# A change to a kernel

A Trainium2 kernel in raw Bass. Each change is traced through the code before it is run; then its result is given, and at the end why.

## The inputs

From the reference program:

~~~python
kernel_name = 'mk_seq_postln_d2_jaxref_r8_1fc8ea'
~~~

The reference program's inputs, by name, type and shape:

~~~text
L0_attn_x: float32 [4, 512, 128]
L0_attn_wq: float32 [16, 64, 128]
L0_attn_wk: float32 [16, 64, 128]
L0_attn_wv: float32 [16, 64, 128]
L0_attn_wo: float32 [128, 1024]
L0_ffn_Wg: float32 [128, 8]
L0_ffn_W1: float32 [8, 128, 256]
L0_ffn_W2: float32 [8, 256, 128]
L1_attn_norm_weight: float32 [128]
L1_attn_Wk: float32 [64, 128]
L1_attn_Wv: float32 [128, 128]
L1_attn_Wq: float32 [64, 128]
L1_attn_eta: float32 [64]
L1_attn_Wout: float32 [128, 128]
L1_ffn_rw1: float32 [128, 128]
L1_ffn_rb1: float32 [128]
L1_ffn_rw2: float32 [128, 8]
L1_ffn_rb2: float32 [8]
L1_ffn_we1: float32 [8, 128, 512]
L1_ffn_be1: float32 [8, 512]
L1_ffn_we2: float32 [8, 512, 128]
L1_ffn_be2: float32 [8, 128]
~~~

## The kernel

This version passes the check below. Parts that the changes do not touch are left out, as marked.

~~~python
import concourse.bass as bass
from concourse import mybir
from contextlib import ExitStack
def seq_postln_kernel(nc, ins, out, scratch):
    f32 = mybir.dt.float32
    u32 = mybir.dt.uint32
    ALU = mybir.AluOpType
    ACT = mybir.ActivationFunctionType
    AX = mybir.AxisListType
    ds = bass.ds
    B, S, D, H, E_DIM = 4, 512, 128, 16, 64
    P = 128
# ... lines 13 to 19 stand in the diff
    EPS_LN, EPS_RMS, ETA_MIN = 1e-5, 1e-6, 1e-6
    CH = 16
    NCH = S // CH
    NU = CH + 3
    NR = 2 * NU
# ... lines 25 to 31 left out
    with ExitStack() as ctx:
        def sb(name, shape, dt=f32, scope=ctx):
            return scope.enter_context(nc.sbuf_tensor(name, shape, dt))
        def sem(name):
            return ctx.enter_context(nc.semaphore(name))
        ident = sb("ident", [P, P])
        x_rows = sb("x_rows", [P, NT, D])
        xT = sb("xT", [P, B * S])
        norm_rows = sb("norm_rows", [P, ST, D])
        seqT = sb("seqT", [P, S])
        bn = sb("bn", [P, ST, 6])
        mv = sb("mv", [P, ST, 2])
        var_eps = sb("var_eps", [P, ST])
        rstd = sb("rstd", [P, ST])
        neg_half = sb("neg_half", [P, ST])
        iota8 = sb("iota8", [P, EX])
        logits = sb("logits", [P, NT, EX])
# ... lines 49 to 52 left out
        gate = sb("gate", [P, NT, EX])
        gate_sum = sb("gate_sum", [P, NT])
        wg = sb("wg", [P, EX])
        w1 = sb("w1", [P, 2, F2])
        w2 = sb("w2", [P, 2, F2 // P, D])
# ... lines 58 to 77 stand in the diff
            wvT1 = sb("wvT1", [P, D], scope=A)
            woutT = sb("woutT", [P, D], scope=A)
            norm_w = sb("norm_w", [P, 1], scope=A)
            eta = sb("eta", [P, F], scope=A)
            eta_col = sb("eta_col", [F, 1], scope=A)
# ... lines 83 to 141 left out
        with ExitStack() as A:
# ... lines 143 to 146 left out
            h1T = sb("h1T", [P, S], scope=A)
            rw1 = sb("rw1", [P, D], scope=A)
            rw2 = sb("rw2", [P, EX], scope=A)
            rb1 = sb("rb1", [P, 1], scope=A)
            rb2 = sb("rb2", [P, EX], scope=A)
# ... lines 152 to 158 stand in the diff
            sem, "exp_done recip_done probs_done transposed probsT_kept".split())
        heads_done, heads_kept, y_pair_done, y_kept, chain = map(
            sem, "heads_done heads_kept y_pair_done y_kept chain".split())
        consts_set, var_made, rstd_made, rows_normed, rows_T, seqT_kept, xT_stored, rows_stored = map(
            sem, "consts_set var_made rstd_made rows_normed rows_T seqT_kept xT_stored rows_stored".split())
        logits_done, logits_kept, shifted, gate_exp, gate_made = map(
            sem, "logits_done logits_kept shifted gate_exp gate_made".split())
        mem_loaded, kv_done, k_low, k_exped, kv_kept, q_done, q_kept, kv_sent, T_kept, T_staged, gram_done, gram_kept = map(
            sem, "mem_loaded kv_done k_low k_exped kv_kept q_done q_kept kv_sent T_kept T_staged gram_done gram_kept".split())
# ... lines 168 to 171 left out
        partial_made, slope_ready, rescaled, rho_made, rho_out, rho_kept, mem_scaled, pe_seen, wT_done, wT_kept = map(
# ... lines 173 to 178 left out
        memT_done, memT_kept, mw_done, mw_kept, mo_done, mo_kept = map(
            sem, "memT_done memT_kept mw_done mw_kept mo_done mo_kept".split())
        d_loaded, h1_done, h1_kept, gate_b_staged, gateT_done, gateT_kept, be_done, be_kept, stored, rms_var, rms_normed = map(
            sem, "d_loaded h1_done h1_kept gate_b_staged gateT_done gateT_kept be_done be_kept stored rms_var rms_normed".split())
        class Mixture:
            def __init__(self, n, width, func, w1_d, w2_d):
                self.tiles, self.func, self.w1_d, self.w2_d, self.width = width // P, func, w1_d, w2_d, width
                self.got = [sem(f"mix{n}_weights0"), sem(f"mix{n}_weights1")]
                self.h_done, self.h_kept = sem(f"mix{n}_h_done"), sem(f"mix{n}_h_kept")
                self.y_done, self.y_kept = sem(f"mix{n}_y_done"), sem(f"mix{n}_y_kept")
        mix1 = Mixture(1, F1, ACT.Relu, ins["W1"], ins["W2"])
# ... lines 190 to 197 stand in the diff
            def __init__(self, eng, counter):
                self.eng, self.counter, self.base, self.n = eng, counter, 0, 0
            def __call__(self, instruction):
# ... lines 201 to 207 stand in the diff
            return (c // 2 + 1) * GROUP_IN
        def now_tab(half):
            return tab[0:B, :] if half else now[:, :]
# ... lines 211 to 219 stand in the diff
                    for slot in range(2):
                        sp.wait_ge(m.y_done, ep * MIX_UNITS + (slot * B + 1))
                        sp.dma_start(w1[:, slot, 0:m.width],
                                     m.w1_d[:, ds(ep * 2 + slot, 1), :].rearrange("p e f -> p (e f)")).then_inc(m.got[slot], 16)
                        sp.dma_start(w2[:, slot, 0:m.tiles, :],
                                     m.w2_d[:, ds(ep * 2 + slot, 1), :, :].rearrange("p e a d -> p (e a) d")).then_inc(m.got[slot], 16)
            sp.sem_inc(mix1.y_done, FREE)
            mixture_weights(mix1)
            sp.wait_ge(mix1.y_done, EX * B + FREE)
# ... lines 229 to 240 left out
            for b in range(B):
                rows = slice(b * NCH, (b + 1) * NCH)
# ... lines 243 to 252 left out
            for c in range(NCH):
# ... lines 254 to 264 left out
                for dst, src in ((gg_rows[0:CH, half, :, :], "g"), (gg_rows[CH:2 * CH, half, :, :], "gm"),
                                 (vv_rows[0:CH, half, :, :], "vt")):
                    steps = scratch[src].rearrange("(b c j) f -> c j b f", b=B, j=CH)[c, :, :, :]
                    sp.dma_start(dst, steps).then_inc(rep_in[half], 16)
            sp.wait_ge(mo_kept, B)
            for dst, src in ((be1T[:, :, :], "be1T"), (be2[:, :], "be2"), (rw1[:, :], "rw1"), (rw2[:, :], "rw2"),
                             (rb1[:, :], "rb1"), (rb2[:, :], "rb2")):
                sp.dma_start(dst, ins[src]).then_inc(d_loaded, 16)
            sp.sem_inc(mix2.y_done, FREE)
            mixture_weights(mix2)
            sp.wait_ge(rows_stored, 4 * B + 1)
            sp.dma_start(out, x_rows[:, :, :]).then_inc(stored, 16)
# ... lines 277 to 287 stand in the diff
                pool.tensor_tensor(rstd[:, :], var_eps[:, :], neg_half[:, :], ALU.pow).then_inc(rstd_made, 1)
                pool.wait_ge(rows_normed, n * B + b + 1)
# ... lines 290 to 309 stand in the diff
                pool.tensor_tensor(rstd[:, :], var_eps[:, :], neg_half[:, :], ALU.pow).then_inc(rstd_made, 1)
                pool.wait_ge(T_kept, b + 1)
                pool.sem_inc(pool_seen, 1)
                pool.tensor_copy(kg_all[:, 0:NCH, ds(b, 1), :].rearrange("p c b j -> p (c b) j"),
                                 kg_b[:, :, :, :].rearrange("p c a j -> p c (a j)"))
                pool.tensor_copy(vT_all[:, :, ds(b, 1), 0:CH].rearrange("p c b j -> p (c b) j"),
                                 vT_b[:, :].rearrange("p (c j) -> p c j", j=CH)).then_inc(T_staged, 1)
            pool.memset(kg_all[:, NCH:NCH + 1, :, :], 0.0).then_inc(T_staged, 1)
# ... lines 318 to 321 left out
            with pool.Fori(0, B) as b:
                pool.wait_ge(gate_made, 2)
                pool.wait_ge(gateT_done, b + 1)
                pool.sem_inc(pool_seen, 1)
                pool.tensor_copy(gate_b[:, :, :], gate[:, ds(b * ST, ST), :]).then_inc(gate_b_staged, 1)
            with pool.Fori(0, B) as b:
                norm_sequence(3, b, None)
        @block.tensor
        def _(pe):
            def transpose_rows(src, bank, n, b):
# ... lines 332 to 412 stand in the diff
                    for j in range(MIX_UNITS + 1):
                        slot, nb = divmod(j, B)
                        if j < MIX_UNITS:
                            if nb == 0:
                                pe.wait_ge(m.got[slot], ep * 32 + 32)
                            for ft in range(m.tiles):
                                n = j * m.tiles + ft
                                pe.wait_ge(m.h_kept, ep * (MIX_UNITS * m.tiles) + n + 1)
                                pe.matmul(banks[n % H_BANKS][:, :], w1[:, slot, ft * P:(ft + 1) * P],
                                          xT[:, nb * S:(nb + 1) * S], start=True, stop=True).then_inc(m.h_done, 1)
                        if j >= 1:
                            slot = (j - 1) // B
                            pe.wait_ge(m.h_kept, ep * (MIX_UNITS * m.tiles) + (j * m.tiles + H_BANKS))
                            pe.wait_ge(m.y_kept, ep * MIX_UNITS + j)
                            for st in range(ST):
                                for ft in range(m.tiles):
                                    y = pe.matmul(banks[4 + (j - 1) % 2][:, st * D:(st + 1) * D],
                                                  hidden[:, (j - 1) % 2, ft, st * P:(st + 1) * P], w2[:, slot, ft, :],
                                                  start=(ft == 0), stop=(ft == m.tiles - 1))
                            y.then_inc(m.y_done, 1)
            pe.wait_ge(xT_stored, B + 1)
            mixture(mix1)
            pe.wait_ge(mem_loaded, 7 * 16)
# ... lines 436 to 442 stand in the diff
                for st in range(ST):
                    m = pe.matmul(pv_bank[:, st * D:(st + 1) * D], seqT[:, st * P:(st + 1) * P], wvT1[:, :], start=True,
                                  stop=True)
                m.then_inc(kv_done, 1)
                pe.matmul(t_bank[0][0:F, :], wqT[:, :], seqT[:, :], start=True, stop=True)
                pe.matmul(t_bank[1][0:F, :], wkT[:, :], seqT[:, :], start=True, stop=True)
                pe.matmul(banks[2][:, :], wvT1[:, :], seqT[:, :], start=True, stop=True).then_inc(q_done, 1)
                pe.wait_ge(T_kept, b + 1)
                pe.wait_ge(gram_kept, b + 1)
# ... lines 452 to 553 left out
            for b in range(B):
                for st in range(ST):
                    i = b * ST + st
                    m = pe.matmul(banks[b][:, st * D:(st + 1) * D], qT[:, i * P:(i + 1) * P], mw[:, b, :], start=True,
                                  stop=True)
                m.then_inc(mo_done, 1)
            pe.wait_ge(d_loaded, 6 * 16)
# ... lines 561 to 567 stand in the diff
                    m = pe.matmul(pv_bank[:, st * EX:(st + 1) * EX], h1T[:, st * P:(st + 1) * P], rw2[:, :], start=True,
                                  stop=True)
                m.then_inc(logits_done, 1)
                pe.wait_ge(logits_kept, B + b + 1)
            with pe.Fori(0, B) as b:
                pe.wait_ge(gate_b_staged, b + 1)
                for st in range(ST):
                    m = pe.transpose(proj_bank[0:EX, st * P:(st + 1) * P], gate_b[:, st, :], ident[:, :])
                m.then_inc(gateT_done, 1)
                pe.wait_ge(gateT_kept, b + 1)
                for st in range(ST):
                    m = pe.matmul(pv_bank[:, st * D:(st + 1) * D], gateT[:, st, :], be2[:, :], start=True, stop=True)
                m.then_inc(be_done, 1)
                pe.wait_ge(be_kept, b + 1)
            pe.wait_ge(xT_stored, 2 * B + 1)
            mixture(mix2)
        @block.vector
        def _(dve):
            link = Chain(dve, chain)
            def norm_sequence(n, b):
                rows = x_rows[:, ds(b * ST, ST), :]
                for st in range(ST):
                    i = dve.bn_stats(bn[:, st, :], x_rows[:, ds(b * ST + st, 1), :].rearrange("p a d -> p (a d)"))
                link(i)
                dve.sem_inc(dve_seen, 1)
                for st in range(ST):
                    i = dve.bn_aggr(mv[:, st, :], bn[:, st, :])
                link(i)
                dve.tensor_scalar(var_eps[:, :], mv[:, :, 1], EPS_LN, None, ALU.add).then_inc(var_made, 1)
                dve.wait_ge(rows_stored, n * B + b + 1)
                dve.wait_ge(rows_T, n * B + b + 1 if n < 3 else 3 * B + 1)
                dve.wait_ge(rstd_made, rstds(n, b))
                for st in range(ST):
                    i = dve.tensor_scalar(norm_rows[:, st, :],
                                          x_rows[:, ds(b * ST + st, 1), :].rearrange("p a d -> p (a d)"), mv[:, st, 0:1],
# ... lines 603 to 609 stand in the diff
                link(i)
                for t in range(NT):
                    i = dve.max_index(top_i[:, t, :], top8[:, t, :], logits[:, t, :])
                link(i)
                dve.tensor_tensor(gate[:, :, :], logits[:, :, :], top8[:, :, 0:1].to_broadcast([P, NT, EX]),
                                  ALU.subtract).then_inc(shifted, 1)
# ... lines 616 to 628 left out
            def mixture(m):
                with dve.Fori(0, EX // 2) as ep:
                    for j in range(MIX_UNITS):
                        slot, nb = divmod(j, B)
                        dve.wait_ge(m.y_done, ep * MIX_UNITS + j + FREE + 1)
                        dve.wait_ge(m.y_kept, ep * MIX_UNITS + max(j - 3, 0) + 2)
                        for st in range(ST):
                            i = nb * ST + st
                            y = dve.scalar_tensor_tensor(out=x_rows[:, i, :], in0=banks[4 + j % 2][:, st * D:(st + 1) * D],
# ... lines 638 to 688 stand in the diff
            dve.wait_ge(rows_stored, B + 1)
            dve.sem_inc(mix1.y_kept, 2)
            mixture(mix1)
            dve.wait_ge(mix1.y_kept, EX * B + 2)
            base = 2 * B + link.n
# ... lines 694 to 709 left out
            base = base + link.n
            L1 = 10
            with dve.Fori(0, B) as b:
# ... lines 713 to 715 left out
                for st in range(ST):
                    i = dve.tensor_tensor_reduce(out=junk[:, st, :], in0=norm_rows[:, st, :], in1=norm_rows[:, st, :],
                                                  scale=1.0, scalar=0.0, op0=ALU.mult, op1=ALU.add,
                                                  accum_out=ms[:, st:st + 1])
# ... lines 720 to 762 left out
            base = base + B * L1
# ... lines 764 to 823 left out
            base = base + link.n
# ... lines 825 to 828 left out
            done = 0
# ... lines 830 to 959 left out
            for b in range(B):
                dve.wait_ge(mo_done, b + 1)
                dst = flat(x_rows[:, b * ST:(b + 1) * ST, :])
# ... lines 963 to 973 left out
            base = base + 2 * B + link.n
            dve.wait_ge(rows_stored, 3 * B + 1)
            with dve.Fori(0, B) as b:
                dve.wait_ge(be_done, b + 1)
                dst = flat(x_rows[:, ds(b * ST, ST), :])
# ... lines 979 to 983 left out
            dve.wait_ge(mix2.y_kept, EX * B + 2)
# ... lines 985 to 988 left out
        def _(act):
            def keep_logits(n, b):
                act.wait_ge(logits_done, n * B + b + 2)
                act.sem_inc(act_seen, 1)
# ... lines 993 to 1028 stand in the diff
                act.preload_act_table(m.func)
                act.sem_inc(m.h_kept, 4)
                with act.Fori(0, EX // 2) as ep:
                    for j in range(MIX_UNITS):
                        slot = j // B
                        for ft in range(m.tiles):
# ... lines 1035 to 1038 left out
                            if m is mix2:
                                act.sem_inc(act_seen, 1)
                                act.activation(hidden[:, j % 2, ft, :], banks[n % 4][:, :], m.func,
                                               bias=be1T[:, ds(ep * 2 + slot, 1), ft:ft + 1].rearrange("p a d -> p (a d)"))\
# ... lines 1043 to 1061 left out
            for c in range(NCH):
# ... lines 1063 to 1077 left out
                for t in range(CH):
                    act.wait_ge(y_made, n0 + t + 1)
                    act.activation(w[:, :, t:t + 1], level[:, 2 * t + 1:2 * t + 2].unsqueeze(1).to_broadcast([B, 2, 1]), ACT.Sqrt,
                                   bias=y[:, t:t + 1], scale=-1.0).then_inc(w_made, 1)
                    if t < CH - 1:
# ... lines 1083 to 1087 left out
                        act.activation(tau[:, t + 1:t + 2], w[:, 0, t:t + 1], ACT.Sqrt, bias=partial[:, new:new + 1],
                                       scale=slope[:, half, t, new:new + 1]).then_inc(tau_made, 1)
# ... lines 1090 to 1123 left out
            act.activation(wT[:, :], banks[3][0:2 * CH, 0:B], ACT.Copy).then_inc(wT_kept, 1)
# ... lines 1125 to 1127 left out
                rows_times_w(b, NCH, 1)
            act.wait_ge(mem_added, NCH)
            act.activation(flat(mem[:, :, :]), banks[4][0:F, :], ACT.Copy).then_inc(mem_made, 1)
            act.wait_ge(rho_out, NCH)
            act.activation(rho_rep[:, :], banks[2][0:F, 0:B], ACT.Copy).then_inc(rho_kept, 1)
            act.preload_act_table(ACT.Silu)
            act.wait_ge(d_loaded, 6 * 16)
            with act.Fori(0, B) as b:
                act.wait_ge(xT_stored, B + b + 1)
                act.wait_ge(logits_done, B + b + 1)
                act.wait_ge(rows_T, 2 * B + b + 2)
                act.activation(seqT[:, :], y_bank[:, :], ACT.Copy).then_inc(seqT_kept, 1)
                act.wait_ge(h1_done, b + 1)
                act.activation(h1T[:, :], proj_bank[:, :], ACT.Silu, bias=rb1[:, 0:1]).then_inc(h1_kept, 1)
                keep_logits(1, b)
            act.wait_ge(shifted, 2)
            act.activation(gate[:, :, :], gate[:, :, :], ACT.Exp).then_inc(gate_exp, 1)
            with act.Fori(0, B) as b:
                act.wait_ge(gateT_done, b + 2)
                act.activation(flat(gateT[:, :, :]), proj_bank[0:EX, :], ACT.Copy).then_inc(gateT_kept, 1)
            mixture(mix2)
_OUT = (128, 16, 128)
def kernel(**inputs):
# ... lines 1151 to 1155 left out
    P = 128
    x = g["L0_attn_x"].reshape(2048, P)
    laid = {
        "ident": np.eye(P, dtype=np.float32),
        "mask": np.concatenate([np.zeros((P, 3 * P), np.float32),
                                np.where(np.triu(np.ones((P, P), bool), 1), np.float32(-8e9), np.float32(0))], 1),
# ... lines 1162 to 1169 stand in the diff
        "W1": g["L0_ffn_W1"].transpose(1, 0, 2),
        "W2": g["L0_ffn_W2"].reshape(8, 2, P, P).transpose(2, 0, 1, 3),
        "wkT": g["L1_attn_Wk"].T,
        "wqT": g["L1_attn_Wq"].T,
        "wvT1": g["L1_attn_Wv"].T,
# ... lines 1175 to 1188 left out
    arrays, ins = {}, {}
    for name, a in laid.items():
        a = np.ascontiguousarray(a)
        arrays["in_" + name] = a
        ins[name] = nc.dram_tensor("in_" + name, a.shape, mb.dt.from_np(a.dtype), kind="ExternalInput").ap()
# ... lines 1194 to 1201 left out
~~~

## The check

Each version is built for the chip and then run in the instruction-level simulator with its race detector on. The run must end, and the outputs must be finite and agree with the reference within bounds. A version can fail by a data race, a semaphore race, a deadlock, NaN or inf, wrong values, a read of memory that it has not written, or a refusal by the build. The simulator fills memory that was never written with NaN and refuses most reads of bytes that still belong to an earlier tile.

## Change 1, to the kernel above

~~~diff
--- before.py
+++ after.py
@@ -13,7 +13,11 @@
     ST = S // P
     NT = B * ST
     HP = H // 2
-    UNITS = 2 * ST
+    STEPS = B * HP * ST
+    TILE_OF = (3, 2, 1, 0)
+    T_LAG, PV_LAG, Y_LAG = 3, 4, 8
+    SLOTS = 5
+    ROWS_AT = HP * ST - 1 + Y_LAG - ST + 2
     EX = 8
     F1, F2 = 256, 512
     F = 64
@@ -58,20 +62,17 @@
         hidden = sb("hidden", [P, 2, F2 // P, S])
         with ExitStack() as A:
             mask = sb("mask", [P, S], scope=A)
-            wq = sb("wq", [E_DIM, H, D], scope=A)
-            wk = sb("wk", [E_DIM, H, D], scope=A)
-            wvT = sb("wvT", [P, (HP + 1) * P], scope=A)
+            wqT0 = sb("wqT0", [P, HP * P], scope=A)
+            wkT0 = sb("wkT0", [P, HP * P], scope=A)
+            wvT = sb("wvT", [P, HP * P], scope=A)
             woT = sb("woT", [P, HP, D], scope=A)
-            qk_all = sb("qk_all", [P, (HP + 1) * 2 * D], scope=A)
-            qk_pair = sb("qk_pair", [P, 2, D], scope=A)
-            query = sb("query", [P, 2, S], scope=A)
-            v_pair = sb("v_pair", [P, ST, P], scope=A)
-            masked = sb("masked", [P, 2, S], scope=A)
-            probs = sb("probs", [P, 3, S], scope=A)
-            row_stats = sb("row_stats", [P, UNITS, 4], scope=A)
-            probsT = sb("probsT", [P, 2, ST, S], scope=A)
+            qk_pair = sb("qk_pair", [P, 2, 2, S], scope=A)
+            v_pair = sb("v_pair", [P, 3, ST, P], scope=A)
+            masked = sb("masked", [P, 2, 2, S], scope=A)
+            probs = sb("probs", [P, SLOTS, 2, S], scope=A)
+            row_stats = sb("row_stats", [P, 8, 2, 4], scope=A)
+            probsT = sb("probsT", [P, 2, 2, ST, S], scope=A)
             headsT = sb("headsT", [P, S], scope=A)
-            xT_b = sb("xT_b", [P, S], scope=A)
         with ExitStack() as A:
             wkT = sb("wkT", [P, F], scope=A)
             wqT = sb("wqT", [P, F], scope=A)
@@ -152,7 +153,7 @@
         banks = [ctx.enter_context(nc.psum_tensor(f"bank{i}", [P, 512], f32)) for i in range(8)]
         s_bank, t_bank = banks[0:3], banks[3:5]
         proj_bank, pv_bank, y_bank = banks[5], banks[6], banks[7]
-        loaded, qk_made, qk_kept, seq_staged, pair_staged = map(sem, "loaded qk_made qk_kept seq_staged pair_staged".split())
+        first_loaded, next_loaded, loaded = map(sem, "first_loaded next_loaded loaded".split())
         proj_done, proj_kept, scores_done, dve_seen, pool_seen, act_seen, masked_done = map(
             sem, "proj_done proj_kept scores_done dve_seen pool_seen act_seen masked_done".split())
         exp_done, recip_done, probs_done, transposed, probsT_kept = map(
@@ -190,8 +191,11 @@
         mix2 = Mixture(2, F2, ACT.Silu, ins["we1"], ins["we2"])
         MIX_UNITS = 2 * B
         FREE = B + 1
-        def unit_width(u):
-            return P * (u % ST + 1)
+        def pair_tile(i):
+            return i // ST, TILE_OF[i % ST]
+        def transposes_to(i):
+            pair, full = divmod(i, ST)
+            return 6 * pair + sum(2 if TILE_OF[j] >= 2 else 1 for j in range(full))
         def flat(ap):
             return ap.rearrange("p a d -> p (a d)")
         class Chain:
@@ -201,7 +205,6 @@
                 self.n += 1
                 instruction.then_inc(self.counter, 1)
                 self.eng.wait_ge(self.counter, self.base + self.n)
-        LOADS = 10 * 16
         SENT = 6 * 16
         GROUP_IN = 3 * 16
         def landed(c):
@@ -211,9 +214,12 @@
         block = ctx.enter_context(nc.Block())
         @block.sync
         def _(sp):
-            for dst, src in ((wq[:, :, :], "wq"), (wk[:, :, :], "wk"), (xT[:, :], "xT"), (ident[:, :], "ident"),
-                             (mask[:, :], "mask"), (wvT[:, 0:HP * P], "wvT"), (woT[:, :, :], "woT"),
-                             (x_rows[:, :, :], "x_rows"), (wg[:, :], "wg"), (iota8[:, :], "iota8")):
+            for dst, src in ((wqT0[:, :], ins["wqT0"]), (xT[:, 0:S], ins["xT"][:, 0:S]), (wkT0[:, :], ins["wkT0"])):
+                sp.dma_start(dst, src).then_inc(first_loaded, 16)
+            for dst, src in ((mask[:, :], "mask"), (wvT[:, :], "wvT"), (ident[:, :], "ident"), (woT[:, :, :], "woT")):
+                sp.dma_start(dst, ins[src]).then_inc(next_loaded, 16)
+            sp.dma_start(xT[:, S:B * S], ins["xT"][:, S:B * S]).then_inc(loaded, 16)
+            for dst, src in ((x_rows[:, :, :], "x_rows"), (wg[:, :], "wg"), (iota8[:, :], "iota8")):
                 sp.dma_start(dst, ins[src]).then_inc(loaded, 16)
             def mixture_weights(m):
                 with sp.Fori(0, EX // 2) as ep:
@@ -277,11 +283,7 @@
             sp.wait_ge(stored, 16)
         @block.gpsimd
         def _(pool):
-            pool.memset(neg_half[:, :], -0.5)
-            pool.memset(wvT[:, HP * P:(HP + 1) * P], 0.0)
-            pool.memset(qk_all[:, HP * 2 * D:(HP + 1) * 2 * D], 0.0).then_inc(consts_set, 1)
-            pool.wait_ge(loaded, LOADS)
-            pool.wait_ge(qk_kept, 4)
+            pool.memset(neg_half[:, :], -0.5).then_inc(consts_set, 1)
             pool.wait_ge(consts_set, 1)
             def norm_sequence(n, b, keep_T):
                 pool.wait_ge(var_made, n * B + b + 1)
@@ -290,20 +292,23 @@
                 pool.sem_inc(pool_seen, 1)
                 pool.tensor_copy(x_rows[:, ds(b * ST, ST), :], norm_rows[:, :, :]).then_inc(rows_stored, 1)
                 if keep_T is not None:
-                    pool.wait_ge(seqT_kept, keep_T * B + b + 1)
+                    pool.wait_ge(seqT_kept, (keep_T - 1) * B + b + 1)
                     pool.sem_inc(pool_seen, 1)
                     pool.tensor_copy(xT[:, ds(b * S, S)], seqT[:, :]).then_inc(xT_stored, 1)
-            for free in (seq_staged, xT_stored, rows_stored, T_staged):
-                pool.sem_inc(free, 1)
-            with pool.Fori(0, B) as b:
-                pool.wait_ge(scores_done, b * (HP * UNITS) + 1)
-                pool.sem_inc(pool_seen, 1)
-                pool.tensor_copy(xT_b[:, :], xT[:, ds(b * S, S)]).then_inc(seq_staged, 1)
-                with pool.Fori(0, HP + 1) as p:
-                    pool.wait_ge(proj_done, (b * (HP + 1) + p) * 3 + 1)
-                    pool.sem_inc(pool_seen, 1)
-                    pool.tensor_copy(flat(qk_pair[:, :, :]), qk_all[:, ds(p * (2 * D), 2 * D)]).then_inc(pair_staged, 1)
-                norm_sequence(0, b, 0)
+            for i in range(STEPS + Y_LAG + 4):
+                if i < STEPS:
+                    W = P * (pair_tile(i)[1] + 1)
+                    pool.wait_ge(recip_done, i + 1)
+                    for hh in range(2):
+                        pool.tensor_scalar(probs[:, i % SLOTS, hh, 0:W], probs[:, i % SLOTS, hh, 0:W],
+                                           row_stats[:, i % 8, hh, 2:3], None, ALU.mult).then_inc(probs_done, 1)
+                b, at = divmod(i - ROWS_AT, HP * ST)
+                if at == 0:
+                    pool.wait_ge(var_made, b + 1)
+                    pool.tensor_tensor(rstd[:, :], var_eps[:, :], neg_half[:, :], ALU.pow).then_inc(rstd_made, 1)
+            pool.sem_inc(xT_stored, 1)
+            pool.sem_inc(rows_stored, B + 1)
+            pool.sem_inc(T_staged, 1)
             with pool.Fori(0, B) as b:
                 norm_sequence(1, b, None)
                 pool.wait_ge(rms_var, b + 1)
@@ -332,81 +337,105 @@
                 for st in range(ST):
                     t = pe.transpose(bank[:, st * P:(st + 1) * P], src[:, st, :], ident[:, :])
                 t.then_inc(rows_T, 1)
-            pe.wait_ge(loaded, LOADS)
-            for g in range(4):
-                for j in range(4):
-                    h = 4 * g + j
-                    m = pe.matmul(banks[g][:, j * D:(j + 1) * D], wq[:, h, :], wk[:, h, :], start=True, stop=True)
-                m.then_inc(qk_made, 1)
-            pe.wait_ge(qk_kept, 4)
-            for free in (scores_done, proj_done, gateT_done, logits_done, rows_T, q_done, gram_done, gram_kept):
+            for free in (gateT_done, logits_done, rows_T, q_done, gram_done, gram_kept):
                 pe.sem_inc(free, 1)
-            with pe.Fori(0, B) as b:
-                def queries(p, hh):
-                    n = b * (HP + 1) + p
-                    if hh == 0:
-                        pe.wait_ge(pair_staged, n + 1)
-                    pe.wait_ge(proj_kept, n * 3 + (hh + 1))
-                    pe.matmul(proj_bank[:, :], qk_pair[:, hh, :], xT_b[:, :], start=True,
-                              stop=True).then_inc(proj_done, 1)
-                def values(p):
-                    pe.wait_ge(proj_kept, (b * (HP + 1) + p) * 3 + 3)
-                    for k in range(ST):
-                        m = pe.matmul(proj_bank[:, k * P:(k + 1) * P], xT_b[:, k * P:(k + 1) * P],
-                                      wvT[:, ds(p * P, P)], start=True, stop=True)
-                    m.then_inc(proj_done, 1)
-                pe.wait_ge(seq_staged, b + 2)
-                queries(0, 0)
-                queries(0, 1)
-                values(0)
-                with pe.Fori(0, HP) as p:
-                    it = b * HP + p
-                    pe.wait_ge(proj_kept, (b * (HP + 1) + p) * 3 + 3)
-                    pe.sem_inc(pe_seen, 1)
-                    def scores(u):
-                        hh, qt = divmod(u, ST)
-                        if u >= 3:
-                            pe.wait_ge(masked_done, it * UNITS + (u - 2))
-                        pe.matmul(s_bank[u % 3][:, 0:unit_width(u)], query[:, hh, qt * P:(qt + 1) * P],
-                                  xT_b[:, 0:unit_width(u)], start=True, stop=True).then_inc(scores_done, 1)
-                    def transposes(u):
-                        pe.wait_ge(probs_done, it * UNITS + (u + 1))
-                        if u >= 2:
-                            pe.wait_ge(probsT_kept, it * UNITS + (u - 1))
-                        for k in range(u % ST + 1):
-                            t = pe.transpose(t_bank[u % 2][:, k * P:(k + 1) * P], probs[:, u % 3, k * P:(k + 1) * P],
-                                             ident[:, :])
+            def project(n, part):
+                if n >= B * HP:
+                    return
+                b, p = divmod(n, HP)
+                columns, sequence = slice(p * P, (p + 1) * P), xT[:, b * S:(b + 1) * S]
+                pe.wait_ge(proj_kept, 3 * n + part)
+                if part == 2:
+                    for st in range(ST):
+                        m = pe.matmul(proj_bank[:, st * P:(st + 1) * P], xT[:, b * S + st * P:b * S + (st + 1) * P],
+                                      wvT[:, columns], start=True, stop=True)
+                else:
+                    m = pe.matmul(proj_bank[:, :], (wqT0, wkT0)[part][:, columns], sequence, start=True, stop=True)
+                m.then_inc(proj_done, 1)
+            def scores(i):
+                n, qt = pair_tile(i)
+                if i >= STEPS:
+                    return
+                if i % ST == 0:
+                    pe.wait_ge(proj_kept, 3 * n + 2)
+                if i >= 2:
+                    pe.wait_ge(masked_done, 2 * i - 1)
+                for hh in range(2):
+                    rows = slice(hh * E_DIM, (hh + 1) * E_DIM)
+                    pe.matmul(s_bank[(2 * i + hh) % 3][:, 0:(qt + 1) * P], qk_pair[rows, n % 2, 0, qt * P:(qt + 1) * P],
+                              qk_pair[rows, n % 2, 1, 0:(qt + 1) * P], start=True, stop=True).then_inc(scores_done, 1)
+            def transposes(i):
+                n, qt = pair_tile(i)
+                use, width = transposes_to(i), (qt + 1) * P
+                for hh in range(2):
+                    shared = qt < 2
+                    pe.wait_ge(probs_done, 2 * i + hh + 1)
+                    if use >= 2 and not (shared and hh):
+                        pe.wait_ge(probsT_kept, use - 1)
+                    at = hh * width if shared else 0
+                    for k in range(qt + 1):
+                        t = pe.transpose(t_bank[use % 2][:, at + k * P:at + (k + 1) * P],
+                                         probs[:, i % SLOTS, hh, k * P:(k + 1) * P], ident[:, :])
+                    if hh or not shared:
                         t.then_inc(transposed, 1)
-                    for u in range(UNITS + 2):
-                        if u < UNITS:
-                            scores(u)
-                        if u == UNITS:
-                            queries(p + 1, 0)
-                        if u >= 2:
-                            transposes(u - 2)
-                    queries(p + 1, 1)
-                    pe.wait_ge(proj_kept, (b * (HP + 1) + p) * 3 + 4)
-                    pe.wait_ge(probsT_kept, it * UNITS + UNITS)
-                    for k in range(ST):
-                        for hh in range(2):
-                            m = pe.matmul(pv_bank[hh * 64:(hh + 1) * 64, k * P:S], v_pair[:, k, hh * 64:(hh + 1) * 64],
-                                          probsT[:, hh, k, k * P:S], start=(k == 0), stop=(k == ST - 1))
+                        use += 1
+            def weighted_values(i):
+                n, qt = pair_tile(i)
+                pe.wait_ge(probsT_kept, transposes_to(i + 1))
+                if i % ST == 0:
+                    pe.wait_ge(proj_kept, 3 * n + 3)
+                    pe.wait_ge(heads_kept, n)
+                for k in range(qt + 1):
+                    for hh in range(2):
+                        m = pe.matmul(pv_bank[hh * E_DIM:(hh + 1) * E_DIM, qt * P:(qt + 1) * P],
+                                      v_pair[:, n % 3, k, hh * E_DIM:(hh + 1) * E_DIM],
+                                      probsT[:, n % 2, hh, k, qt * P:(qt + 1) * P], start=(k == 0), stop=(k == qt))
+                if i % ST == ST - 1:
                     m.then_inc(heads_done, 1)
-                    values(p + 1)
-                    pe.wait_ge(heads_kept, it + 1)
-                    pe.wait_ge(y_kept, it + 1)
+            def add_heads(n):
+                b, p = divmod(n, HP)
+                pe.wait_ge(heads_kept, n + 1)
+                if p == 0 and b > 0:
+                    pe.wait_ge(y_kept, b)
+                for st in range(ST):
+                    m = pe.matmul(y_bank[:, st * D:(st + 1) * D], headsT[:, st * P:(st + 1) * P], woT[:, p, :],
+                                  start=(p == 0 and st == 0), stop=(p == HP - 1 and st == ST - 1))
+                m.then_inc(y_pair_done, 1)
+            pe.wait_ge(first_loaded, 3 * 16)
+            project(0, 0)
+            project(0, 1)
+            pe.wait_ge(next_loaded, 4 * 16)
+            scores(0)
+            project(0, 2)
+            for i in range(STEPS + Y_LAG + 8):
+                n, j = divmod(i, ST)
+                if i == 3:
+                    pe.wait_ge(loaded, 4 * 16)
+                if 0 <= i - T_LAG < STEPS:
+                    transposes(i - T_LAG)
+                if j < 3:
+                    project(n + 1, j)
+                scores(i + 1)
+                if 0 <= i - PV_LAG < STEPS:
+                    weighted_values(i - PV_LAG)
+                if j == 0 and 0 <= n - Y_LAG // ST < B * HP:
+                    add_heads(n - Y_LAG // ST)
+                b, at = divmod(i - ROWS_AT, HP * ST)
+                if at == 2 and 0 <= b < B:
+                    pe.wait_ge(proj_kept, min(3 * n + 6, 3 * B * HP))
+                    pe.wait_ge(rows_normed, b + 1)
                     for st in range(ST):
-                        m = pe.matmul(y_bank[:, st * D:(st + 1) * D], headsT[:, st * P:(st + 1) * P],
-                                      woT[:, ds(p, 1), :].rearrange("p a d -> p (a d)"), start=True, stop=True)
-                    m.then_inc(y_pair_done, 1)
-                pe.wait_ge(rows_normed, b + 1)
-                transpose_rows(norm_rows, y_bank, 0, b)
-                pe.wait_ge(seqT_kept, b + 1)
-                for st in range(ST):
-                    m = pe.matmul(pv_bank[:, st * EX:(st + 1) * EX], seqT[:, st * P:(st + 1) * P], wg[:, :], start=True,
-                                  stop=True)
-                m.then_inc(logits_done, 1)
-                pe.wait_ge(logits_kept, b + 1)
+                        t = pe.transpose(proj_bank[:, st * P:(st + 1) * P], x_rows[:, b * ST + st, :], ident[:, :])
+                    t.then_inc(rows_T, 1)
+                    pe.wait_ge(xT_stored, b + 1)
+                if at == 6 and 0 <= b < B:
+                    pe.wait_ge(proj_kept, min(3 * n + 6, 3 * B * HP))
+                    for st in range(ST):
+                        i_row = b * S + st * P
+                        m = pe.matmul(proj_bank[:, st * EX:(st + 1) * EX], xT[:, i_row:i_row + P], wg[:, :], start=True,
+                                      stop=True)
+                    m.then_inc(logits_done, 1)
+                    pe.wait_ge(logits_kept, b + 1)
             def mixture(m):
                 H_BANKS = 4
                 with pe.Fori(0, EX // 2) as ep:
@@ -436,7 +465,7 @@
             with pe.Fori(0, B) as b:
                 pe.wait_ge(rms_normed, b + 1)
                 transpose_rows(rms_rows, y_bank, 1, b)
-                pe.wait_ge(seqT_kept, B + b + 1)
+                pe.wait_ge(seqT_kept, b + 1)
                 for st in range(ST):
                     pe.matmul(proj_bank[:, st * F:(st + 1) * F], seqT[:, st * P:(st + 1) * P], wkT[:, :], start=True,
                               stop=True)
@@ -561,7 +590,7 @@
             with pe.Fori(0, B) as b:
                 pe.wait_ge(rows_normed, 2 * B + b + 1)
                 transpose_rows(norm_rows, y_bank, 2, b)
-                pe.wait_ge(seqT_kept, 2 * B + b + 1)
+                pe.wait_ge(seqT_kept, B + b + 1)
                 pe.matmul(proj_bank[:, :], rw1[:, :], seqT[:, :], start=True, stop=True).then_inc(h1_done, 1)
                 pe.wait_ge(h1_kept, b + 1)
                 for st in range(ST):
@@ -603,7 +632,7 @@
                                           rstd[:, st:st + 1], ALU.subtract, ALU.mult)
                 i.then_inc(rows_normed, 1)
             def rstds(n, b):
-                return (b + 1) if n == 0 else (B + 2 * b + 1) if n == 1 else (n + 1) * B + b + 1
+                return (B + 2 * b + 1) if n == 1 else (n + 1) * B + b + 1
             def make_gate(n):
                 for t in range(NT):
                     i = dve.max(top8[:, t, :], logits[:, t, :])
@@ -638,51 +667,66 @@
                                                          scalar=gate[:, i, ds(ep * 2 + slot, 1)], in1=x_rows[:, i, :],
                                                          op0=ALU.mult, op1=ALU.add)
                         y.then_inc(m.y_kept, 1)
-            dve.wait_ge(loaded, LOADS)
-            for g in range(4):
-                dve.wait_ge(qk_made, g + 1)
-                dve.tensor_copy(qk_all[:, g * 512:(g + 1) * 512], banks[g][:, :]).then_inc(qk_kept, 1)
-            for free in (proj_kept, y_kept):
-                dve.sem_inc(free, 1)
-            with dve.Fori(0, B) as b:
-                def keep_queries(p):
-                    for hh in range(2):
-                        dve.wait_ge(proj_done, (b * (HP + 1) + p) * 3 + (hh + 2))
-                        dve.tensor_copy(query[:, hh, :], proj_bank[:, :]).then_inc(proj_kept, 1)
-                keep_queries(0)
-                with dve.Fori(0, HP) as p:
-                    it = b * HP + p
-                    def mask_max(u):
-                        W = unit_width(u)
-                        if u >= 2:
-                            dve.wait_ge(exp_done, it * UNITS + (u - 1))
-                        dve.wait_ge(scores_done, it * UNITS + (u + 2))
-                        dve.sem_inc(dve_seen, 1)
-                        dve.tensor_tensor_reduce(out=masked[:, u % 2, 0:W], in0=s_bank[u % 3][:, 0:W],
-                                                 in1=mask[:, S - W:S], scale=-0.125, scalar=3.0e38, op0=ALU.add,
-                                                 op1=ALU.min, accum_out=row_stats[:, u, 0:1]).then_inc(masked_done, 1)
-                    def normalise(u):
-                        W = unit_width(u)
-                        dve.wait_ge(exp_done, it * UNITS + (u + 1))
-                        dve.reciprocal(row_stats[:, u, 2:3], row_stats[:, u, 1:2]).then_inc(recip_done, 1)
-                        dve.wait_ge(recip_done, it * UNITS + (u + 1))
-                        dve.tensor_scalar(probs[:, u % 3, 0:W], probs[:, u % 3, 0:W], row_stats[:, u, 2:3], None,
-                                          ALU.mult).then_inc(probs_done, 1)
-                    for u in range(UNITS + 1):
-                        if u < UNITS:
-                            mask_max(u)
-                        if u >= 1:
-                            normalise(u - 1)
-                    keep_queries(p + 1)
-                    dve.wait_ge(heads_done, it + 1)
+            def keep_projection(n, part):
+                if n >= B * HP:
+                    return
+                if n >= 2 and part < 2:
+                    dve.wait_ge(scores_done, 2 * ST * (n - 1))
+                if n >= 3 and part == 2:
+                    dve.wait_ge(heads_done, n - 2)
+                dve.wait_ge(proj_done, 3 * n + part + 1)
+                dst = flat(v_pair[:, n % 3, :, :]) if part == 2 else qk_pair[:, n % 2, part, :]
+                dve.tensor_copy(dst, proj_bank[:, :]).then_inc(proj_kept, 1)
+            def mask_max(i, hh):
+                W, u = P * (pair_tile(i)[1] + 1), 2 * i + hh
+                if i >= 2:
+                    dve.wait_ge(exp_done, u - 3)
+                dve.wait_ge(scores_done, u + 1)
+                dve.tensor_tensor_reduce(out=masked[:, i % 2, hh, 0:W], in0=s_bank[u % 3][:, 0:W], in1=mask[:, S - W:S],
+                                         scale=-0.125, scalar=3.0e38, op0=ALU.add, op1=ALU.min,
+                                         accum_out=row_stats[:, i % 8, hh, 0:1]).then_inc(masked_done, 1)
+            keep_projection(0, 0)
+            keep_projection(0, 1)
+            dve.wait_ge(next_loaded, 4 * 16)
+            keep_projection(0, 2)
+            for i in range(STEPS + Y_LAG + 4):
+                n, j = divmod(i, ST)
+                if i < STEPS:
+                    mask_max(i, 0)
+                    mask_max(i, 1)
+                if 1 <= i <= STEPS:
+                    dve.wait_ge(exp_done, 2 * i)
+                    dve.reciprocal(row_stats[:, (i - 1) % 8, :, 2], row_stats[:, (i - 1) % 8, :, 1]).then_inc(recip_done, 1)
+                if j < 3:
+                    keep_projection(n + 1, j)
+                done = i - PV_LAG - (ST - 1)
+                if done % ST == 0 and 0 <= done < STEPS:
+                    pair = done // ST
+                    dve.wait_ge(heads_done, pair + 1)
+                    dve.wait_ge(y_pair_done, pair)
                     dve.tensor_copy(headsT[:, :], pv_bank[:, :]).then_inc(heads_kept, 1)
-                    dve.wait_ge(y_pair_done, it + 1)
-                    dve.wait_ge(y_kept, it + 1)
-                    dst = flat(x_rows[:, ds(b * ST, ST), :])
-                    dve.tensor_tensor(dst, y_bank[:, :], dst, ALU.add).then_inc(y_kept, 1)
-                dve.wait_ge(y_kept, (b + 1) * HP + 1)
-                link.base, link.n = b * 2, 0
-                norm_sequence(0, b)
+                b, at = divmod(i - ROWS_AT, HP * ST)
+                if at == 0 and 0 <= b < B:
+                    if b == 0:
+                        dve.wait_ge(loaded, 4 * 16)
+                    rows = flat(x_rows[:, b * ST:(b + 1) * ST, :])
+                    dve.wait_ge(y_pair_done, (b + 1) * HP)
+                    dve.tensor_tensor(rows, y_bank[:, :], rows, ALU.add).then_inc(y_kept, 1)
+                    dve.wait_ge(y_kept, b + 1)
+                    for st in range(ST):
+                        s = dve.bn_stats(bn[:, st, :], x_rows[:, b * ST + st, :])
+                    link(s)
+                    for st in range(ST):
+                        s = dve.bn_aggr(mv[:, st, :], bn[:, st, :])
+                    link(s)
+                    dve.tensor_scalar(var_eps[:, :], mv[:, :, 1], EPS_LN, None, ALU.add).then_inc(var_made, 1)
+                if at == 1 and 0 <= b < B:
+                    dve.wait_ge(rstd_made, b + 1)
+                    for st in range(ST):
+                        s = dve.tensor_scalar(x_rows[:, b * ST + st, :], x_rows[:, b * ST + st, :], mv[:, st, 0:1],
+                                              rstd[:, st:st + 1], ALU.subtract, ALU.mult)
+                    s.then_inc(rows_normed, 1)
+            assert link.n == 2 * B, link.n
             link.base, link.n = 2 * B, 0
             dve.wait_ge(logits_kept, B)
             make_gate(0)
@@ -993,36 +1037,44 @@
                 act.activation(logits[:, ds(b * ST, ST), :], pv_bank[:, 0:ST * EX].rearrange("p (a d) -> p a d", d=EX),
                                ACT.Copy).then_inc(logits_kept, 1)
             act.preload_act_table(ACT.Exp)
-            with act.Fori(0, B) as b:
-                def keep_values(p):
-                    act.wait_ge(proj_done, (b * (HP + 1) + p) * 3 + 4)
-                    act.activation(flat(v_pair[:, :, :]), proj_bank[:, :], ACT.Copy).then_inc(proj_kept, 1)
-                keep_values(0)
-                with act.Fori(0, HP) as p:
-                    it = b * HP + p
-                    def exps(u):
-                        W = unit_width(u)
-                        act.wait_ge(masked_done, it * UNITS + (u + 1))
-                        act.activation(probs[:, u % 3, 0:W], masked[:, u % 2, 0:W], ACT.Exp, bias=row_stats[:, u, 0:1],
-                                       scale=-1.0, accum_out=row_stats[:, u, 1:2]).then_inc(exp_done, 1)
-                    def keepT(u):
-                        hh, qt = divmod(u, ST)
-                        act.wait_ge(transposed, it * UNITS + (u + 1))
-                        act.activation(probsT[:, hh, 0:qt + 1, qt * P:(qt + 1) * P],
-                                       t_bank[u % 2][:, 0:unit_width(u)].rearrange("p (k q) -> p k q", q=P),
+            def exps(i, hh):
+                W, u = P * (pair_tile(i)[1] + 1), 2 * i + hh
+                if i >= SLOTS:
+                    act.wait_ge(transposed, transposes_to(i - SLOTS + 1))
+                act.wait_ge(masked_done, u + 1)
+                act.activation(probs[:, i % SLOTS, hh, 0:W], masked[:, i % 2, hh, 0:W], ACT.Exp,
+                               bias=row_stats[:, i % 8, hh, 0:1], scale=-1.0,
+                               accum_out=row_stats[:, i % 8, hh, 1:2]).then_inc(exp_done, 1)
+            def keep_transposes(i):
+                n, qt = pair_tile(i)
+                use, width, queries = transposes_to(i), (qt + 1) * P, slice(qt * P, (qt + 1) * P)
+                if i % ST == 0 and n >= 2:
+                    act.wait_ge(heads_done, n - 1)
+                if qt < 2:
+                    act.wait_ge(transposed, use + 1)
+                    act.activation(probsT[:, n % 2, :, 0:qt + 1, queries],
+                                   t_bank[use % 2][:, 0:2 * width].rearrange("p (h k q) -> p h k q", h=2, q=P),
+                                   ACT.Copy).then_inc(probsT_kept, 1)
+                else:
+                    for hh in range(2):
+                        act.wait_ge(transposed, use + hh + 1)
+                        act.activation(probsT[:, n % 2, hh, 0:qt + 1, queries],
+                                       t_bank[(use + hh) % 2][:, 0:width].rearrange("p (k q) -> p k q", q=P),
                                        ACT.Copy).then_inc(probsT_kept, 1)
-                    for u in range(UNITS + 2):
-                        if u < UNITS:
-                            exps(u)
-                        if u >= 2:
-                            keepT(u - 2)
-                    act.wait_ge(heads_done, it + 1)
-                    keep_values(p + 1)
-                act.wait_ge(xT_stored, b + 1)
-                act.wait_ge(logits_done, b + 1)
-                act.wait_ge(rows_T, b + 2)
-                act.activation(seqT[:, :], y_bank[:, :], ACT.Copy).then_inc(seqT_kept, 1)
-                keep_logits(0, b)
+            for i in range(STEPS + Y_LAG + 8):
+                if i < STEPS:
+                    exps(i, 0)
+                    exps(i, 1)
+                if 0 <= i - T_LAG < STEPS:
+                    keep_transposes(i - T_LAG)
+                b, at = divmod(i - ROWS_AT, HP * ST)
+                if at == 2 and 0 <= b < B:
+                    act.wait_ge(rows_T, b + 2)
+                    act.activation(xT[:, b * S:(b + 1) * S], proj_bank[:, :], ACT.Copy).then_inc(xT_stored, 1)
+                if at == 6 and 0 <= b < B:
+                    act.wait_ge(logits_done, b + 2)
+                    act.activation(logits[:, b * ST:(b + 1) * ST, :],
+                                   proj_bank[:, 0:ST * EX].rearrange("p (a d) -> p a d", d=EX), ACT.Copy).then_inc(logits_kept, 1)
             act.wait_ge(shifted, 1)
             act.activation(gate[:, :, :], gate[:, :, :], ACT.Exp).then_inc(gate_exp, 1)
             def mixture(m):
@@ -1162,8 +1214,8 @@
         "iota8": np.tile(np.arange(8, dtype=np.float32), (P, 1)),
         "xT": x.T,
         "x_rows": x.reshape(16, P, P).transpose(1, 0, 2),
-        "wq": g["L0_attn_wq"].transpose(1, 0, 2),
-        "wk": g["L0_attn_wk"].transpose(1, 0, 2),
+        "wqT0": g["L0_attn_wq"].reshape(1024, P).T,
+        "wkT0": g["L0_attn_wk"].reshape(1024, P).T,
         "wvT": g["L0_attn_wv"].reshape(1024, P).T,
         "woT": g["L0_attn_wo"].T.reshape(8, P, P).transpose(1, 0, 2),
         "wg": g["L0_ffn_Wg"],
~~~

### Trace

1. The diff, in order.
- Constants: STEPS = 4·8·4 = 128, SLOTS 5, ROWS_AT = 32−1+8−4+2 = 37.
- SBUF: wqT0/wkT0 replace wq/wk; qk_pair, v_pair, masked, probs, row_stats and probsT gain ring slots; qk_all, query and xT_b go.
- Semaphores: first_loaded and next_loaded join loaded.
- Helpers: pair_tile, transposes_to.
- SP: three load groups (3, 4 and 4 DMAs).
- Pool: normalises probs and raises the first-phase rstd; keep_T index shifts by B; xT_stored, rows_stored and T_staged get later increments.
- PE: static schedule over s_bank, t_bank, proj_bank, pv_bank and y_bank; seqT_kept waits shift.
- DVE: rstds, keep_projection, mask_max, headsT and row statistics.
- ACT: exps, keep_transposes, xT and logits copies.
- Host: wqT0/wkT0 layouts.

2. Loads. first_loaded reaches 48 from wqT0, the first 512 columns of xT, and wkT0; PE waits for `3 * 16`. next_loaded reaches 64, covering mask, wvT, ident and woT; PE waits before scores(0) and DVE before mask_max. loaded reaches 64: the xT remainder, x_rows, wg, iota8. PE waits for it at i = 3. The first use of sequence 1 is project(8, 0) at i = 28, later. Each wait asks for its group's full total, so partial DMA completions cannot meet it. Closed.

3. Projection bank. project(0,0) needs proj_kept 0, project(0,1) needs 1, project(0,2) needs 2. DVE keeps each after proj_done 1, 2, 3. A middle case, n = 5 part 0, needs proj_kept 15, the whole of pair 4. qk_pair slot n%2 is rewritten for n ≥ 2 after `scores_done, 2 * ST * (n - 1)`: n = 2 waits for 8, all scores of pair 0. v_pair slot n%3 at n = 3 waits for heads_done 1. Those orders hold.

4. Score banks, the first trips. Each unit u = 2i+hh writes `s_bank[(2 * i + hh) % 3]`, and DVE reads the same bank in mask_max. So unit u may be written only after unit u−3 is masked, which is masked_done ≥ u−2.
- i = 0: units 0 and 1, banks 0 and 1, fresh.
- i = 1: units 2 and 3, banks 2 and 0. Unit 3 needs masked_done ≥ 1.
- i = 2: units 4 and 5, banks 1 and 2. Unit 5 needs masked_done ≥ 3; the wait is 2·2−1 = 3.
- i = 127: units 254 and 255 need 253; the wait is 253.
The formula 2i−1 would give 1 at i = 1, exactly the need, but the guard is `if i >= 2:`. Does another wait cover unit 3?

5. PE around unit 3: scores(0), project(0,2), then loop i = 0, with no transposes as 0−3 < 0. project(1,0) waits for `proj_kept, 3 * n + part` = 3. Then scores(1): i % ST = 1, so no proj_kept wait, and no masked_done wait. Its second matmul writes bank 0, columns 0:384.
DVE: keep_projection(0,2) raises proj_kept to 3, then mask_max(0,0) waits for scores_done 1 and reads s_bank[0], columns 0:512. proj_kept 3 therefore comes from the instruction before the reader of bank 0, so it does not cover that reader. The project(1,0) matmul itself waits for nothing later.
After proj_kept 3, PE has project(1,0), unit 2 and unit 3 to run, while DVE runs the PSUM read over 512 columns. Neither side waits for the other: the DVE read waits only for unit 0's score, and PE waits for no masked_done until scores(2). The same bytes and bank are written by TensorE and read by VectorE with no edge. The Trainium skill on PSUM says such same-bank, same-quadrant accesses are neither arbitrated nor stalled and colliding reads return wrong data. This is an unordered pair in every schedule, whatever the actual timing.

6. Probabilities. exps(i) for i ≥ 5 waits for transposes_to(i−4) uses: i = 5 waits for transposes_to(1) = 2, both heads of step 0, so slot 0 is free. masked slot i%2: exp_done u−3 at i = 2, hh = 0 is 1, the exp of unit 0. Pool scales after recip_done i+1, and PE waits for probs_done 2i+hh+1. Row_stats slots, eight deep, outlast these lags. Pool tensor_scalar works in SBUF only, legal.

7. Transposes. Tiles 3 and 2 use one t_bank each per head; tiles 1 and 0 share a use, with widths 256 and 128, total at most 512. Use ≥ 2 waits for probsT_kept use−1: the last occupant, use−2, is kept. For shared hh = 1 the wait made for hh = 0 suffices. weighted_values waits for transposes_to(i+1). Its two heads write partition quadrants 0–1 and 2–3, so their starts do not clear each other's bits. Different query tiles in one bank are separate groups run one after another, and a completed column is not accumulated again. Closed.

8. y_bank. add_heads starts only at p = 0, st = 0. That clears the bank's bits; later blocks with start False overwrite on first touch and accumulate for p > 0. This matches the skill's idiom of one `first_mm` per bank with disjoint columns. y_kept b orders the next sequence after the evacuation.

9. Row statistics on Pool. DVE and PE guard with `0 <= b < B`; Pool has just `if at == 0:`. At i = 5, divmod(−32, 32) = (−1, 0). Pool waits for var_made 0, reads var_eps, which nothing has written, and raises rstd_made to 1. DVE's later `wait_ge(rstd_made, b + 1)` at b = 0 is then already met, so rstd is read without waiting for the true one. A second fault, five steps into the Pool loop.

10. xT_stored. ACT increments four times and Pool once after its loop. Pool's increment follows its last pow, while PE's b = 3 wait asks for 4: three from ACT plus Pool's one can meet it before ACT's fourth copy lands. A third fault, late in the phase.

11. Ranking. The bank 0 pair of step 5 lies at units 0 and 3, ahead of the never-written read at Pool i = 5 and far ahead of the xT_stored wait. It needs no special timing to be unordered. The forecast is a data race on s_bank[0] between the matmul of unit 3 and DVE's mask_max(0,0); the next likeliest first report is the never-written var_eps.

Verdict before the run: it fails with a data race (chance of passing: 3 in 100).

### Result

The version failed with a data race.

~~~text
PsumBankConflict: PSUM bank conflict (core 0): PE WRITE(bank0) and the earlier DVE READ(bank0) both use PSUM bank 0, partitions 0-31, and nothing orders them: the earlier instruction is DVE instruction #4 and engine PE is only synchronized with DVE instructions through #3.
Prior Instruction I-6642 : DVE TENSOR_TENSOR_REDUCE_ADD_MIN wait:S[scores_done]>=1 out=[dt.float32@masked_set:[[2048, 128], [1, 512]], dt.float32@row_stats_set:[[64, 128], [1, 1]]] in=[dt.float32@bank0_set:[[512, 128], [1, 512]], dt.float32@mask_set:[[512, 128], [1, 512]], 300000000000000000000000000000000000000, -0.125] isa_opcode=174 verify=True op_name=TENSOR_TENSOR_REDUCE_ADD_MIN rd1_en=True subdim=0 shape=CustomDveShape.TTSS imm2=0.0 row=1 perf_max=0 stateful=False 
Current Instruction I-1004 :  PE Matmult out=[dt.float32@bank0_set:[[512, 128], [1, 384]]] in=[dt.float32@qk_pair_set+131584:[[2048, 64], [1, 384]], dt.float32@qk_pair_set+131328:[[2048, 64], [1, 128]]] start_tensor_calc=True stop_tensor_calc=True tile_size=(64, 128) tile_position=(64, 0)  update:S[scores_done]++1
~~~

## Trying a fix

Step 5 found this. I-1004 is the matmul of unit 3, writing 384 columns of bank0; I-6642 is `mask_max(0, 0)`, DVE instruction #4, while PE knows DVE only through #3. `scores(1)` needs the wait at 1. Steps 9 and 10 name two further faults, mended too.

~~~diff
--- before.py
+++ after.py
@@ -304,7 +304,8 @@
                                            row_stats[:, i % 8, hh, 2:3], None, ALU.mult).then_inc(probs_done, 1)
                 b, at = divmod(i - ROWS_AT, HP * ST)
-                if at == 0:
+                if at == 0 and 0 <= b < B:
                     pool.wait_ge(var_made, b + 1)
                     pool.tensor_tensor(rstd[:, :], var_eps[:, :], neg_half[:, :], ALU.pow).then_inc(rstd_made, 1)
+            pool.wait_ge(xT_stored, B)
             pool.sem_inc(xT_stored, 1)
             pool.sem_inc(rows_stored, B + 1)
@@ -359,5 +360,5 @@
                 if i % ST == 0:
                     pe.wait_ge(proj_kept, 3 * n + 2)
-                if i >= 2:
+                if i >= 1:
                     pe.wait_ge(masked_done, 2 * i - 1)
                 for hh in range(2):
~~~

At i = 1 the wait asks for masked_done 1, which DVE can give after `scores(0)`, so bank 0 is ordered without a deadlock. Pool then raises rstd_made only at i = 37, 69, 101 and 133, four times. Its increment of xT_stored follows all four ACT copies, and ACT needs nothing that Pool does later. The remaining risk lies in left-out lines that count y_kept or T_staged, and in the long static schedule. Chance of passing: 82 in 100.

The patched version passed the check.

The run confirms that the three edits together pass; the patched version was not run on a chip, and no edit was tested alone. By the code each cures its fault and keeps the change's schedule. The price is that Pool's `rows_stored` and `T_staged` increments now also wait for ACT's fourth copy. Step 10 could instead be mended by dropping Pool's `xT_stored` increment and lowering the later waits on that count by one; lines left out may hold further waits on it.

## Why change 1 failed

The rule comes from the message and from the Trainium skill's page on PSUM: two engines on one bank and quadrant need an order. That page says the chip neither arbitrates nor stalls, raises `PSUM_COLLISION`, and colliding reads mostly get wrong data. The matmul could also overwrite scores not yet read. A chip is thus exposed to harm; whether the accesses overlap in time there was not run.

Before the change, the guard `if u >= 3:` and the wait for `u - 2` masked units covered the first reuse inside a pair, since one call of `scores` wrote one unit. Now one call writes two.

The trace in hindsight. Step 5 decided it, after step 4 tabulated the bank reuse and found i = 1 unguarded.

The result does not reach steps 9 and 10. By the code both are real. On Pool, i = 5 gives (−1, 0), so the unguarded branch reads unwritten `var_eps` and raises `rstd_made` early. Pool's `xT_stored` increment was ordered neither after PE's b = 3 wait nor after the increments that this wait is meant to count, so it could stand in for ACT's fourth; the patched version orders it after them. Neither fault was shown by a run of its own.

To carry over. When a matmul schedule rotates units over a ring of PSUM banks and a guard skips the reuse wait on early trips, list the bank of each of the first units and check that the first reuse, which may be the second head of a trip, is ordered after the reader, for example by a wait on the reader or on a later compute instruction of its engine; a wait on the instruction before the reader is not enough.
